# Four-layer causal ALiBi transformer with a top-2 mixture-of-experts branch

A Trainium2 kernel in raw Bass, and a series of changes to it. Each change is traced through the code, then its result is given.

Each engine runs its own instruction stream, and counting semaphores with thresholds that grow with the layer index l order the streams. Per layer, the kernel normalizes xr, projects queries, keys and values, and splits queries and keys into three bfloat16 parts staged through DRAM. It then runs eight attention units of four heads, computing one unit's maxima while the previous unit's exponentials and value products run. Two dense experts of the gated branch are interleaved with the layer's start and accumulate into acc, and the feed-forward block runs after the output projection. All matmul results share the eight banks of one PSUM tensor PS, so each bank passes between the tensor engine and its readers by semaphore waits.

## The inputs

The reference program's inputs, by name, type and shape:

~~~text
L0_attn_x: float32 [2, 1024, 128]
L0_attn_in_proj_w: float32 [4, 384, 128]
L0_attn_in_proj_b: float32 [4, 384]
L0_attn_out_proj_w: float32 [4, 128, 128]
L0_attn_out_proj_b: float32 [4, 128]
L0_attn_ffn1_w: float32 [4, 512, 128]
L0_attn_ffn1_b: float32 [4, 512]
L0_attn_ffn2_w: float32 [4, 128, 512]
L0_attn_ffn2_b: float32 [4, 128]
L0_attn_ln1_w: float32 [4, 128]
L0_attn_ln1_b: float32 [4, 128]
L0_attn_ln2_w: float32 [4, 128]
L0_attn_ln2_b: float32 [4, 128]
L0_attn_final_w: float32 [128]
L0_attn_final_b: float32 [128]
L0_ffn_router_w: float32 [128, 8]
L0_ffn_router_b: float32 [8]
L0_ffn_w1: float32 [8, 128, 512]
L0_ffn_b1: float32 [8, 512]
L0_ffn_w2: float32 [8, 512, 128]
L0_ffn_b2: float32 [8, 128]
~~~

## The kernel

This version passes the check below.

~~~python
from contextlib import ExitStack
import concourse.bass as bass
from concourse import mybir
F32 = mybir.dt.float32
BF16 = mybir.dt.bfloat16
U32 = mybir.dt.uint32
ALU = mybir.AluOpType
ACT = mybir.ActivationFunctionType
AXX = mybir.AxisListType.X
ds = bass.ds
B, T, D, L, H, F, E = 2, 1024, 128, 4, 16, 512, 8
P = 128
HD = D // H
NT = B * T // P
TB = T // P
G = 4
UN = B * H // G
FT = F // P
ROWS = 64
MROW = 56
EPS = 1e-5
QSCALE = float(HD) ** -0.5
Q_PARTS = (0, 0, 1, 0, 2, 1)
K_PARTS = (0, 1, 0, 2, 0, 1)
P1_GROUPS = []
for _i in range(TB):
    for _c in range(1 if _i < 4 else 2):
        P1_GROUPS.append((_i, _c, 512 * _c, min(512, P * (_i + 1) - 512 * _c)))
P1N = G * len(P1_GROUPS)
T_AFTER = 3
P2_JOBS = [(qh, kt, max(512 * qh, P * kt), 512 * (qh + 1) - max(512 * qh, P * kt))
           for qh in range(2) for kt in range(4 * (qh + 1))]
JOBN = len(P2_JOBS)
JOB_AFTER = (3, 4, 4, 5, 6, 6, 7, 8, 8, 9, 10, 11)
CH = 12
def p1_places(with_turn):
    places = {}
    pos = 0
    for g in range(len(P1_GROUPS)):
        if with_turn and g == T_AFTER:
            places["turn"] = pos
            pos += 1
        for h in range(G):
            places[G * g + h] = pos
            pos += 1
    return places
def build(nc, x, cA, rA, cB, moe, router_w, rb_b2, fin, ident, identb, iota, m1, m2, kcon, qcon, out):
    with ExitStack() as ctx:
        def sb(name, shape, dt=F32):
            return ctx.enter_context(nc.sbuf_tensor(name, shape, dt))
        def sem(name):
            return ctx.enter_context(nc.semaphore(name))
        def dram(name, shape, dt=F32):
            return nc.dram_tensor(name, shape, dt, kind="Internal").ap()
        PS = ctx.enter_context(nc.psum_tensor("PS", [P, 8, 512], F32))
        kst = dram("kst", [B, H, ROWS, T], BF16)
        qst = dram("qst", [B, H, ROWS, T], BF16)
        onum = dram("onum", [UN, G * HD, T])
        oden = dram("oden", [UN * G, T])
        orec = dram("orec", [UN * G, T])
        idf = sb("idf", [P, P])
        idb = sb("idb", [P, P], BF16)
        io8 = sb("io8", [P, E])
        mk1 = sb("mk1", [P, 2, P], BF16)
        mk2 = sb("mk2", [P, 2, P], BF16)
        mhalf = sb("mhalf", [P, TB])
        rw = sb("rw", [P, E])
        rb = sb("rb", [P, E])
        b2e = sb("b2e", [E, D])
        finw = sb("finw", [P, 2, D])
        wA = sb("wA", [P, 3 * D + 4])
        wV = sb("wV", [P, D])
        wR = sb("wR", [P, 2, D])
        wB = sb("wB", [P, D + 2])
        NW = 2 * F + FT
        wE = [sb(f"wE{i}", [P, NW]) for i in range(3)]
        xin = sb("xin", [P, NT, D])
        xr = sb("xr", [P, NT, D])
        acc = sb("acc", [P, NT, D])
        xc = sb("xc", [P, NT, D])
        xn0T = sb("xn0T", [P, B, T])
        xnT = sb("xnT", [P, B, T])
        st = sb("st", [P, 2, TB, 6])
        mv = sb("mv", [P, 2, TB, 2])
        ve = sb("ve", [P, 2, TB])
        rstd = sb("rstd", [P, 2, TB])
        lg = sb("lg", [P, NT, E])
        v8 = sb("v8", [P, NT, E])
        i8 = sb("i8", [P, NT, E], U32)
        i8f = sb("i8f", [P, NT, E])
        gd = sb("gd", [P, NT])
        ge = sb("ge", [P, NT])
        g1 = sb("g1", [P, NT])
        g2 = sb("g2", [P, NT])
        eq = sb("eq", [P, 2, NT, E])
        gate = sb("gate", [P, NT, E])
        gT = sb("gT", [E, NT * P])
        x32 = sb("x32", [P, B, 2, T])
        OT = x32[:, :, 0, :]
        rT = x32[:, :, 1, :]
        parts = sb("parts", [P, 3, B, 2, T], BF16)
        vsb = sb("vsb", [P, UN, TB, G * HD])
        vbuf = sb("vbuf", [P, 2, TB, G, 32])
        Kop = sb("Kop", [P, 2, 2, T], BF16)
        Qop = sb("Qop", [P, 2, 2, T], BF16)
        mx = sb("mx", [P, 2, TB, G, 2])
        negm = sb("negm", [P, 2, TB, G])
        mres = sb("mres", [P, 2, TB, G])
        mp = sb("mp", [P, 2, TB, G, 3], BF16)
        mrow = sb("mrow", [G * 3, 2, T], BF16)
        PR = sb("PR", [P, 4, 2, 512])
        osb = sb("osb", [P, 2, 512])
        den = sb("den", [P, 2, P])
        hb = sb("hb", [P, 2, FT, 512])
        gcur = sb("gcur", [P, 2, NT])
        names = """c_const c_x c_wA c_wB c_stg0 c_stg1 c_con c_den c_rec c_OT c_out
            s_lnst s_lnag s_lnve s_lnrs s_lnxc s_lnT s_lnev
            s_ms s_lgp s_lg s_v8 s_i8 s_gd s_ge s_g s_gate s_gTp s_gT s_a0p s_a0
            s_qk s_q32 s_v s_vev s_hi s_r s_mid s_lo s_bias
            s_p1 s_p1m s_negm s_mpool s_turn s_mrow s_vb
            s_s2 s_exp s_pv s_oev s_rc s_onT s_wo s_woev
            s_h s_gelu s_y s_yev s_fin""".split()
        S = {n: sem(n) for n in names}
        c_ldl = [sem(f"c_ldl{i}") for i in range(2)]
        c_ldr = [sem(f"c_ldr{i}") for i in range(2)]
        c_m = [sem(f"c_m{i}") for i in range(2)]
        c_o = [sem(f"c_o{i}") for i in range(2)]
        s_gc = sem("s_gc")
        passed = sem("passed")
        c_stg = [S["c_stg0"], S["c_stg1"]]
        ODMA = 16 * 5
        CR_EXP, CR_PV, CR_OEV, CR_GELU, CR_Y, CR_YEV, CR_M = 2, 2, 1, 4, 2, 4, 1
        block = ctx.enter_context(nc.Block())
        kcov = kcon.rearrange("h r t -> h (r t)")
        qcov = qcon.rearrange("h r t -> h (r t)")
        xv = x.rearrange("b (t p) d -> p (b t) d", p=P)
        ov = out.rearrange("b (t p) d -> p (b t) d", p=P)
        kun = kst.rearrange("b (g a j) r t -> (b g) (j r) a t", a=2, j=2)
        qun = qst.rearrange("b (g a j) r t -> (b g) (j r) a t", a=2, j=2)
        stage_places, first_places = p1_places(True), p1_places(False)
        turn_bank = 5 + stage_places["turn"] % 3
        TURN = PS[:, turn_bank, :].bitcast(BF16)[0:3 * G, :]
        def wait_apart(eng, semaphore, value):
            eng.wait_ge(semaphore, value)
            eng.sem_inc(passed, 1)
        @block.sync
        def _(sp):
            for h in range(2):
                sp.dma_start(xin[:, TB * h:TB * h + TB, :], xv[:, TB * h:TB * h + TB, :]).then_inc(S["c_x"], 16)
            for dst, src in ((idf[:, :], ident), (idb[:, :], identb), (io8[:, :], iota), (mk1[:, :, :], m1),
                             (mk2[:, :, :], m2), (rw[:, :], router_w),
                             (rb[:, :], rb_b2[0:1, 0:E].to_broadcast([P, E])),
                             (b2e[:, :], rb_b2[1:1 + E, :]),
                             (finw[:, :, :], fin.unsqueeze(0).to_broadcast([P, 2, D]))):
                sp.dma_start(dst, src).then_inc(S["c_const"], 16)
            for b in range(B):
                for dst, src in ((kst, kcov), (qst, qcov)):
                    sp.dma_start(dst[b, :, 6 * HD:ROWS, :].rearrange("h r t -> h (r t)"), src)\
                        .then_inc(S["c_con"], 16)
            sp.wait_ge(S["c_con"], 64)
            def load(u, U, par, half):
                c = (c_ldl, c_ldr)[half][par]
                cols = slice(512 * half, 512 * half + 512)
                sp.dma_start(Qop[:, par, :, cols], qun[ds(u, 1), :, :, cols].rearrange("u p a t -> (u p) a t"))\
                    .then_inc(c, 16)
                sp.dma_start(Kop[:, par, :, cols], kun[ds(u, 1), :, :, cols].rearrange("u p a t -> (u p) a t"))\
                    .then_inc(c, 16)
            def minus_max(U, par):
                sp.wait_ge(S["s_mrow"], U + 1 + CR_M)
                for h in range(G):
                    sp.dma_start(Qop[64 * (h % 2) + MROW:64 * (h % 2) + MROW + 3, par, h // 2, :],
                                 mrow[3 * h:3 * h + 3, par, :]).then_inc(c_m[par], 16)
            def outputs(u, U, qh):
                sp.wait_ge(S["s_oev"], 2 * U + qh + 1 + CR_OEV)
                cols = slice(512 * qh, 512 * qh + 512)
                for h in range(G):
                    sp.dma_start(onum[ds(u, 1), HD * h:HD * h + HD, cols].rearrange("u r t -> (u r) t"),
                                 osb[32 * h:32 * h + HD, qh, :]).then_inc(c_o[qh], 16)
                sp.dma_start(oden[ds(G * u, G), cols], osb[HD:P:32, qh, :]).then_inc(c_o[qh], 16)
            def stage(l, u, par, more):
                U = 8 * l + u
                minus_max(U, par)
                outputs(u, U, 0)
                if more:
                    sp.wait_ge(S["s_s2"], 24 * U + 16)
                    load(u + 2, U, par, 0)
                    sp.wait_ge(S["s_s2"], 24 * U + 24)
                    load(u + 2, U, par, 1)
                outputs(u, U, 1)
            with sp.Fori(0, L, 1) as l:
                sp.dma_start(wA[:, :], cA[ds(l, 1), :, :].rearrange("l p n -> (l p) n")).then_inc(S["c_wA"], 16)
                sp.dma_start(wV[:, :], rA[ds(l, 1), 0, :].to_broadcast([P, D])).then_inc(S["c_wA"], 16)
                for e in range(2):
                    sp.dma_start(wE[e][:, :], moe[ds(2 * l + e, 1), :, :].rearrange("l p n -> (l p) n"))\
                        .then_inc(S["c_wA"], 16)
                for b in range(B):
                    for s, stg, which in ((0, qst, Q_PARTS), (1, kst, K_PARTS)):
                        for part, done in ((0, "s_hi"), (1, "s_mid"), (2, "s_lo")):
                            sp.wait_ge(S[done], 4 * l + 2 * b + s + 1)
                            for blk in range(6):
                                if which[blk] == part:
                                    sp.dma_start(stg[b, :, HD * blk:HD * blk + HD, :], parts[:, part, b, s, :])\
                                        .then_inc(c_stg[b], 16)
                    wait_apart(sp, c_stg[b], 192 * (l + 1))
                    if b == 0:
                        for u in range(2):
                            for half in range(2):
                                load(u, 8 * l + u, u, half)
                        sp.dma_start(wB[:, :], cB[ds(l, 1), :, NW:]
                                     .rearrange("l p n -> (l p) n")).then_inc(S["c_wB"], 16)
                        sp.dma_start(wE[2][:, :], cB[ds(l, 1), :, 0:NW]
                                     .rearrange("l p n -> (l p) n")).then_inc(S["c_wB"], 16)
                        sp.dma_start(wR[:, :, :], rA[ds(l, 1), 1:3, :].to_broadcast([P, 2, D]))\
                            .then_inc(S["c_wB"], 16)
                with sp.Fori(0, UN // 2 - 1, 1) as i:
                    stage(l, 2 * i, 0, True)
                    stage(l, 2 * i + 1, 1, True)
                stage(l, UN - 2, 0, False)
                stage(l, UN - 1, 1, False)
                for qh in range(2):
                    sp.wait_ge(c_o[qh], ODMA * (8 * l + 8) + ODMA)
                for b in range(B):
                    rows = slice(UN * G // 2 * b, UN * G // 2 * (b + 1))
                    sp.dma_start(den[:, b, :], oden[rows, :].rearrange("h (c n) -> (h c) n", n=P))\
                        .then_inc(S["c_den"], 16)
                    sp.dma_start(OT[:, b, :], onum[4 * b:4 * b + 4, :, :].rearrange("u r t -> (u r) t"))\
                        .then_inc(S["c_OT"], 16)
                for b in range(B):
                    rows = slice(UN * G // 2 * b, UN * G // 2 * (b + 1))
                    sp.wait_ge(S["s_rc"], 2 * l + b + 1)
                    sp.dma_start(orec[rows, :].rearrange("h (c n) -> (h c) n", n=P), den[:, b, :])\
                        .then_inc(S["c_rec"], 16)
                sp.wait_ge(S["c_rec"], 32 * l + 32)
                for b in range(B):
                    rows = slice(UN * G // 2 * b, UN * G // 2 * (b + 1))
                    sp.dma_start(rT[:, b, :], orec[rows, :].unsqueeze(1).to_broadcast([H, HD, T]))\
                        .then_inc(S["c_OT"], 16)
            for h in range(2):
                sp.wait_ge(S["s_fin"], 4 * h + 4)
                sp.dma_start(ov[:, TB * h:TB * h + TB, :], xc[:, TB * h:TB * h + TB, :]).then_inc(S["c_out"], 16)
            sp.wait_ge(S["c_out"], 32)
        @block.gpsimd
        def _(pool):
            pool.memset(mhalf[:, :], -0.5).then_inc(S["s_ms"], 1)
            pool.memset(vbuf[:, :, :, :, :], 1.0).then_inc(S["s_ms"], 1)
            pool.memset(mx[:, :, :, :, :], -3.0e38).then_inc(S["s_ms"], 1)
            pool.wait_ge(S["s_ms"], 3)
            def rstd_of(idx, h):
                pool.wait_ge(S["s_lnve"], idx + 1)
                pool.tensor_tensor(rstd[:, h, :], ve[:, h, :], mhalf[:, :], ALU.pow).then_inc(S["s_lnrs"], 1)
            def split(l, b, s):
                n = 4 * l + 2 * b + s
                pool.wait_ge(S["s_hi"], n + 1)
                pool.tensor_tensor(x32[:, b, s, :], x32[:, b, s, :], parts[:, 0, b, s, :], ALU.subtract)\
                    .then_inc(S["s_r"], 1)
                pool.wait_ge(S["s_mid"], n + 1)
                pool.tensor_tensor(parts[:, 2, b, s, :], x32[:, b, s, :], parts[:, 1, b, s, :], ALU.subtract)\
                    .then_inc(S["s_lo"], 1)
            def add_bias(row):
                pool.tensor_tensor(xr[:, :, :], xr[:, :, :], wR[:, row:row + 1, :].to_broadcast([P, NT, D]), ALU.add)\
                    .then_inc(S["s_bias"], 1)
            def values(u, par):
                pool.tensor_copy(vbuf[:, par, :, :, 0:HD],
                                 vsb[:, ds(u, 1), :, :].rearrange("p u k (g e) -> p (u k) g e", g=G))\
                    .then_inc(S["s_vb"], 1)
            def max_parts(U, par):
                wait_apart(pool, S["s_negm"], U + 1)
                pool.tensor_copy(mp[:, par, :, :, 0], negm[:, par, :, :]).then_inc(S["s_mpool"], 1)
                pool.wait_ge(S["s_mpool"], 4 * U + 1)
                pool.tensor_tensor(mres[:, par, :, :], negm[:, par, :, :], mp[:, par, :, :, 0], ALU.subtract)\
                    .then_inc(S["s_mpool"], 1)
                wait_apart(pool, S["s_mpool"], 4 * U + 2)
                pool.tensor_copy(mp[:, par, :, :, 1], mres[:, par, :, :]).then_inc(S["s_mpool"], 1)
                pool.wait_ge(S["s_mpool"], 4 * U + 3)
                pool.tensor_tensor(mp[:, par, :, :, 2], mres[:, par, :, :], mp[:, par, :, :, 1], ALU.subtract)\
                    .then_inc(S["s_mpool"], 1)
            def stage(l, u, par):
                U = 8 * l + u
                wait_apart(pool, S["s_pv"], 12 * U + CR_PV)
                values(u + 1, 1 - par)
                max_parts(U + 1, 1 - par)
            for h in range(2):
                rstd_of(h, h)
            with pool.Fori(0, L, 1) as l:
                for h in range(2):
                    rstd_of(4 * l + 2 + h, h)
                for b in range(B):
                    for s in range(2):
                        split(l, b, s)
                wait_apart(pool, S["s_vev"], 2 * l + 2)
                values(0, 0)
                max_parts(8 * l, 0)
                pool.wait_ge(S["c_wB"], 48 * (l + 1))
                pool.wait_ge(S["s_lnxc"], 4 * l + 4)
                add_bias(0)
                with pool.Fori(0, UN // 2 - 1, 1) as i:
                    stage(l, 2 * i, 0)
                    stage(l, 2 * i + 1, 1)
                stage(l, UN - 2, 0)
                for h in range(2):
                    rstd_of(4 * l + 4 + h, h)
                pool.wait_ge(S["s_lnxc"], 4 * l + 6)
                add_bias(1)
            for h in range(2):
                rstd_of(4 * L + 2 + h, h)
        @block.scalar
        def _(act):
            act.sem_inc(S["s_exp"], CR_EXP)
            act.sem_inc(S["s_oev"], CR_OEV)
            act.sem_inc(S["s_gelu"], CR_GELU)
            act.sem_inc(S["s_mrow"], CR_M)
            def ln_out(idx, h, dst, w):
                act.wait_ge(S["s_lnT"], idx + 1)
                src = PS[:, 4 + 2 * h:6 + 2 * h, :]
                if w is None:
                    act.activation(dst[:, h, :], src, ACT.Copy).then_inc(S["s_lnev"], 1)
                else:
                    act.activation(dst[:, h, :], src, ACT.Identity, scale=w[0], bias=w[1]).then_inc(S["s_lnev"], 1)
            def gelu(l, c):
                m = CH * l + c
                for f in range(FT):
                    act.wait_ge(S["s_h"], 4 * m + f + 1)
                    if f == 0:
                        act.wait_ge(S["s_y"], m - 1 + CR_Y)
                    act.activation(hb[:, c % 2, f, :], PS[:, f, :], ACT.Gelu,
                                   bias=wE[c // 4][:, 2 * F + f:2 * F + f + 1]).then_inc(S["s_gelu"], 1)
            def turn_out(U, par):
                act.wait_ge(S["s_turn"], U + 1)
                act.activation(mrow[:, par, :], TURN, ACT.Copy).then_inc(S["s_mrow"], 1)
            def exps(U, t):
                n = P2_JOBS[t][3]
                for a in range(2):
                    c = 2 * t + a
                    act.wait_ge(S["s_s2"], 24 * U + c + 1)
                    if a == 0:
                        act.wait_ge(S["s_pv"], 12 * U + t - 1 + CR_PV)
                    act.activation(PR[:, 2 * (t % 2) + a, :, 0:n], PS[:, 2 * (c % 2):2 * (c % 2) + 2, 0:n], ACT.Exp)\
                        .then_inc(S["s_exp"], 1)
            def sums_out(U, qh):
                act.wait_ge(S["s_pv"], 12 * U + (4, 12)[qh] + CR_PV)
                act.wait_ge(c_o[qh], ODMA * U + ODMA)
                act.activation(osb[:, qh, :], PS[:, 4, :], ACT.Copy).then_inc(S["s_oev"], 1)
            def stage(l, u, par):
                U = 8 * l + u
                turn_out(U, par)
                for t in range(JOBN):
                    exps(U, t)
                    if t == 5:
                        sums_out(U, 0)
                sums_out(U, 1)
            for h in range(2):
                ln_out(h, h, xn0T, None)
            act.wait_ge(S["s_gd"], 1)
            act.activation(ge[:, :], gd[:, :], ACT.Exp).then_inc(S["s_ge"], 1)
            act.wait_ge(S["s_gTp"], 1)
            act.activation(gT[:, :], PS[0:E, 4:8, :], ACT.Copy).then_inc(S["s_gT"], 1)
            with act.Fori(0, L, 1) as l:
                act.wait_ge(S["c_wA"], 64 * (l + 1))
                for h in range(2):
                    ln_out(4 * l + 2 + h, h, xnT, (wA[:, 3 * D:3 * D + 1], wA[:, 3 * D + 1:3 * D + 2]))
                for b in range(B):
                    for s in range(2):
                        n = 4 * l + 2 * b + s
                        act.wait_ge(S["s_q32"], n + 1)
                        act.activation(parts[:, 0, b, s, :], x32[:, b, s, :], ACT.Copy).then_inc(S["s_hi"], 1)
                        act.wait_ge(S["s_r"], n + 1)
                        act.activation(parts[:, 1, b, s, :], x32[:, b, s, :], ACT.Copy).then_inc(S["s_mid"], 1)
                for c in range(8):
                    gelu(l, c)
                with act.Fori(0, UN // 2 - 1, 1) as i:
                    stage(l, 2 * i, 0)
                    stage(l, 2 * i + 1, 1)
                stage(l, UN - 2, 0)
                stage(l, UN - 1, 1)
                act.wait_ge(S["c_wB"], 48 * (l + 1))
                for h in range(2):
                    ln_out(4 * l + 4 + h, h, xnT, (wB[:, D:D + 1], wB[:, D + 1:D + 2]))
                for c in range(8, 12):
                    gelu(l, c)
        @block.tensor
        def _(pe):
            pe.sem_inc(S["s_pv"], CR_PV)
            pe.sem_inc(S["s_y"], CR_Y)
            def ln_turn(idx, h, src):
                pe.wait_ge(S["s_lnxc"], idx + 1)
                for t in range(TB):
                    last = pe.transpose(PS[:, 4 + 2 * h + t // 4, P * (t % 4):P * (t % 4) + P], src[:, TB * h + t, :],
                                        idf[:, :])
                last.then_inc(S["s_lnT"], 1)
            def expert_h(l, c, src):
                m = CH * l + c
                w = wE[c // 4]
                tok = src[:, (c % 4) // 2, 512 * (c % 2):512 * (c % 2) + 512]
                for f in range(FT):
                    pe.wait_ge(S["s_gelu"], 4 * m - 4 + f + 1 + CR_GELU)
                    pe.matmul(PS[:, f, :], w[:, P * f:P * f + P], tok, start=True, stop=True).then_inc(S["s_h"], 1)
            def expert_y(l, c):
                m = CH * l + c
                w = wE[c // 4]
                pe.wait_ge(S["s_gelu"], 4 * m + 4 + CR_GELU)
                pe.wait_ge(S["s_yev"], m + CR_YEV)
                for j in range(4):
                    for f in range(FT):
                        last = pe.matmul(PS[:, 4, P * j:P * j + P], hb[:, c % 2, f, P * j:P * j + P],
                                         w[:, F + P * f:F + P * f + P], start=(f == 0), stop=(f == FT - 1))
                last.then_inc(S["s_y"], 1)
            def p1_group(U, par, g, places):
                i, c, k0, n = P1_GROUPS[g]
                diag = P * i >= k0 and P * i < k0 + n
                for h in range(G):
                    k = G * g + h
                    pos = places[k]
                    if pos >= 3:
                        before = next(q for q, p in places.items() if p == pos - 3)
                        if before == "turn":
                            pe.wait_ge(S["s_mrow"], U - 1 + 1 + CR_M)
                        else:
                            pe.wait_ge(S["s_p1m"], P1N * U + before + 1)
                    elif "turn" in places:
                        pe.wait_ge(S["s_negm"], U)
                    a, j = h // 2, h % 2
                    bank = 5 + pos % 3
                    r = slice(ROWS * j, ROWS * j + MROW)
                    rr = slice(ROWS * j, ROWS * j + ROWS)
                    last = pe.matmul(PS[:, bank, 0:n], Qop[r, par, a, P * i:P * i + P], Kop[r, par, a, k0:k0 + n],
                                     start=True, stop=not diag)
                    if diag:
                        for cc in range(2):
                            o = n - P + 64 * cc
                            last = pe.matmul(PS[:, bank, o:o + 64], mk1[rr, cc, :], idb[rr, rr],
                                             start=False, stop=(cc == 1))
                    last.then_inc(S["s_p1"], 1)
            def operands(n, par, half):
                pe.wait_ge((c_ldl, c_ldr)[half][par], 32 * (n + 1))
            def turn(U, par, more):
                pe.wait_ge(S["s_mpool"], 4 * U + 4)
                if more:
                    pe.wait_ge(S["s_p1m"], P1N * U + P1N + 1 +
                               next(k for k, p in stage_places.items() if p == stage_places["turn"] - 3))
                for i in range(TB):
                    last = pe.transpose(TURN[:, P * i:P * i + P],
                                        mp[:, par, i, :, :].rearrange("p g c -> p (g c)"), idb[:, :])
                last.then_inc(S["s_turn"], 1)
            def p2_scores(U, par, t):
                qh, kt, q0, n = P2_JOBS[t]
                for a in range(2):
                    c = 2 * t + a
                    pe.wait_ge(S["s_exp"], 24 * U + c - 1 + CR_EXP)
                    diag = P * kt >= 512 * qh
                    for j in range(2):
                        rr = slice(ROWS * j, ROWS * j + ROWS)
                        last = pe.matmul(PS[:, 2 * (c % 2) + j, 0:n], Kop[rr, par, a, P * kt:P * kt + P],
                                         Qop[rr, par, a, q0:q0 + n], start=True, stop=not diag)
                    if diag:
                        for cc in range(2):
                            for j in range(2):
                                rr = slice(ROWS * j, ROWS * j + ROWS)
                                last = pe.matmul(PS[:, 2 * (c % 2) + j, 64 * cc:64 * cc + 64], mk2[rr, cc, :],
                                                 idb[rr, rr], start=False, stop=(cc == 1))
                    last.then_inc(S["s_s2"], 1)
            def p2_values(U, par, t):
                qh, kt, q0, n = P2_JOBS[t]
                if t == 0:
                    pe.wait_ge(S["s_vb"], U + 1)
                if kt == 0:
                    pe.wait_ge(S["s_oev"], 2 * U + qh + CR_OEV)
                pe.wait_ge(S["s_exp"], 24 * U + 2 * t + 2 + CR_EXP)
                for h in range(G):
                    last = pe.matmul(PS[32 * h:32 * h + 32, 4, q0 - 512 * qh:512], vbuf[:, par, kt, h, :],
                                     PR[:, 2 * (t % 2) + h // 2, h % 2, 0:n],
                                     start=(kt == 0), stop=(kt == 4 * qh + 3))
                last.then_inc(S["s_pv"], 1)
            def stage(l, u, par, nth, more):
                U = 8 * l + u
                nxt = nth + par
                def jobs(g):
                    for t in range(JOBN):
                        if JOB_AFTER[t] == g:
                            if t == 0:
                                pe.wait_ge(c_m[par], 64 * (nth + 1))
                            p2_scores(U, par, t)
                            if t >= 1:
                                p2_values(U, par, t - 1)
                for g in range(len(P1_GROUPS)):
                    if g == T_AFTER:
                        turn(U, par, more)
                    if more:
                        if g == 0:
                            operands(nxt, 1 - par, 0)
                        if g == 4:
                            operands(nxt, 1 - par, 1)
                        p1_group(U + 1, 1 - par, g, stage_places)
                    jobs(g)
                p2_values(U, par, JOBN - 1)
            pe.wait_ge(S["c_const"], 16 * 9)
            for h in range(2):
                ln_turn(h, h, xr)
            pe.wait_ge(S["s_lnev"], 2)
            for t in range(NT):
                last = pe.matmul(PS[:, 4, E * t:E * t + E], xn0T[:, t // TB, P * (t % TB):P * (t % TB) + P], rw[:, :],
                                 start=True, stop=True)
            last.then_inc(S["s_lgp"], 1)
            pe.wait_ge(S["s_gate"], 1)
            for t in range(NT):
                last = pe.transpose(PS[0:E, 4 + t // 4, P * (t % 4):P * (t % 4) + P], gate[:, t, :], idf[:, :])
            last.then_inc(S["s_gTp"], 1)
            pe.wait_ge(S["s_gT"], 1)
            for t in range(NT):
                last = pe.matmul(PS[:, t // 4, P * (t % 4):P * (t % 4) + P], gT[:, P * t:P * t + P], b2e[:, :],
                                 start=True, stop=True)
            last.then_inc(S["s_a0p"], 1)
            pe.wait_ge(S["s_a0"], 1)
            with pe.Fori(0, L, 1) as l:
                for h in range(2):
                    ln_turn(4 * l + 2 + h, h, xc)
                pe.wait_ge(S["c_wA"], 64 * (l + 1))
                for b in range(B):
                    pe.wait_ge(S["s_lnev"], 4 * l + 3 + b)
                    for s in range(2):
                        if b == 1:
                            pe.wait_ge(S["s_q32"], 4 * l + s + 1)
                        for n in range(2):
                            last = pe.matmul(PS[:, 2 * s + n, :], wA[:, D * s:D * s + D],
                                             xnT[:, b, 512 * n:512 * n + 512], start=True, stop=True)
                        last.then_inc(S["s_qk"], 1)
                    for t in range(TB):
                        last = pe.matmul(PS[:, 4 + 2 * b + t // 4, P * (t % 4):P * (t % 4) + P],
                                         xnT[:, b, P * t:P * t + P], wA[:, 2 * D:3 * D], start=True, stop=True)
                    last.then_inc(S["s_v"], 1)
                pe.wait_ge(S["s_vev"], 2 * l + 2)
                pe.wait_ge(S["s_q32"], 4 * l + 4)
                expert_h(l, 0, xn0T)
                for c in range(1, 4):
                    expert_h(l, c, xn0T)
                    expert_y(l, c - 1)
                operands(4 * l, 0, 0)
                for c in range(4, 8):
                    expert_h(l, c, xn0T)
                    for g in range(3 * (c - 4), 3 * (c - 4) + 3):
                        if g == 4:
                            operands(4 * l, 0, 1)
                        p1_group(8 * l, 0, g, first_places)
                    expert_y(l, c - 1)
                expert_y(l, 7)
                wait_apart(pe, S["s_yev"], 12 * l + 8 + CR_YEV)
                with pe.Fori(0, UN // 2 - 1, 1) as i:
                    stage(l, 2 * i, 0, 4 * l + i, True)
                    stage(l, 2 * i + 1, 1, 4 * l + i, True)
                stage(l, UN - 2, 0, 4 * l + 3, True)
                stage(l, UN - 1, 1, 4 * l + 3, False)
                pe.wait_ge(S["s_oev"], 16 * l + 16 + CR_OEV)
                pe.wait_ge(S["c_wB"], 48 * (l + 1))
                for b in range(B):
                    pe.wait_ge(S["s_onT"], 2 * l + b + 1)
                    for t in range(TB):
                        last = pe.matmul(PS[:, 2 * b + t // 4, P * (t % 4):P * (t % 4) + P],
                                         OT[:, b, P * t:P * t + P], wB[:, 0:D], start=True, stop=True)
                    last.then_inc(S["s_wo"], 1)
                for h in range(2):
                    ln_turn(4 * l + 4 + h, h, xc)
                pe.wait_ge(S["s_lnev"], 4 * l + 5)
                expert_h(l, 8, xnT)
                for c in range(9, 12):
                    if c == 10:
                        pe.wait_ge(S["s_lnev"], 4 * l + 6)
                    expert_h(l, c, xnT)
                    expert_y(l, c - 1)
                expert_y(l, 11)
        @block.vector
        def _(dve):
            dve.sem_inc(S["s_yev"], CR_YEV)
            for qh in range(2):
                dve.sem_inc(c_o[qh], ODMA)
            def ln_stats(idx, h, src, dst):
                for t in range(TB):
                    last = dve.bn_stats(st[:, h, t, :], src[:, TB * h + t, :])
                last.then_inc(S["s_lnst"], 1)
                wait_apart(dve, S["s_lnst"], idx + 1)
                for t in range(TB):
                    last = dve.bn_aggr(mv[:, h, t, :], st[:, h, t, :])
                last.then_inc(S["s_lnag"], 1)
                dve.wait_ge(S["s_lnag"], idx + 1)
                dve.tensor_scalar(ve[:, h, :], mv[:, h, :, 1], EPS, None, ALU.add).then_inc(S["s_lnve"], 1)
            def ln_apply(idx, h, src, dst):
                dve.wait_ge(S["s_lnrs"], idx + 1)
                for t in range(TB):
                    last = dve.tensor_scalar(dst[:, TB * h + t, :], src[:, TB * h + t, :], mv[:, h, t, 0:1],
                                             rstd[:, h, t:t + 1], ALU.subtract, ALU.mult)
                last.then_inc(S["s_lnxc"], 1)
            def expert_out(l, c):
                m = CH * l + c
                dve.wait_ge(S["s_y"], m + 1 + CR_Y)
                if c < 8:
                    dve.wait_ge(S["s_yev"], m - 3 + CR_YEV)
                    for j in range(4):
                        t = 4 * (c % 4) + j
                        last = dve.scalar_tensor_tensor(out=acc[:, t, :], in0=PS[:, 4, P * j:P * j + P],
                                                        scalar=gcur[:, c // 4, t:t + 1], in1=acc[:, t, :],
                                                        op0=ALU.mult, op1=ALU.add)
                else:
                    t = 4 * (c % 4)
                    last = dve.tensor_tensor(xr[:, t:t + 4, :], PS[:, 4, :].rearrange("p (t d) -> p t d", t=4),
                                             xr[:, t:t + 4, :], ALU.add)
                last.then_inc(S["s_yev"], 1)
            def maxima(U, par, g):
                i, c, k0, n = P1_GROUPS[g]
                for h in range(G):
                    k = G * g + h
                    dve.wait_ge(S["s_p1"], P1N * U + k + 1)
                    bank = 5 + places[k] % 3
                    dve.tensor_reduce(mx[:, par, i, h, c:c + 1], PS[:, bank, 0:n], AXX, ALU.max)\
                        .then_inc(S["s_p1m"], 1)
            def neg_max(U, par):
                dve.wait_ge(S["s_p1m"], P1N * U + P1N)
                dve.tensor_reduce(negm[:, par, :, :], mx[:, par, :, :, :], AXX, ALU.max, negate=True)\
                    .then_inc(S["s_negm"], 1)
            for h in range(2):
                dve.wait_ge(S["c_x"], 16 * 2)
                ln_stats(h, h, xin, xr)
                ln_apply(h, h, xin, xr)
            dve.wait_ge(S["c_const"], 16 * 9)
            dve.wait_ge(S["s_lgp"], 1)
            dve.tensor_tensor(lg[:, :, :], PS[:, 4, 0:NT * E].rearrange("p (t e) -> p t e", e=E),
                              rb[:, :].unsqueeze(1).to_broadcast([P, NT, E]), ALU.add).then_inc(S["s_lg"], 1)
            dve.wait_ge(S["s_lg"], 1)
            for t in range(NT):
                last = dve.max(v8[:, t, :], lg[:, t, :])
            last.then_inc(S["s_v8"], 1)
            dve.wait_ge(S["s_v8"], 1)
            dve.tensor_tensor(gd[:, :], v8[:, :, 1], v8[:, :, 0], ALU.subtract).then_inc(S["s_gd"], 1)
            for t in range(NT):
                last = dve.max_index(i8[:, t, :], v8[:, t, :], lg[:, t, :])
            last.then_inc(S["s_i8"], 1)
            dve.wait_ge(S["s_i8"], 1)
            dve.tensor_copy(i8f[:, :, :], i8[:, :, :]).then_inc(S["s_g"], 1)
            dve.wait_ge(S["s_ge"], 1)
            dve.tensor_scalar(gd[:, :], ge[:, :], 1.0, None, ALU.add).then_inc(S["s_g"], 1)
            dve.wait_ge(S["s_g"], 2)
            dve.reciprocal(g1[:, :], gd[:, :]).then_inc(S["s_g"], 1)
            for k in range(2):
                dve.tensor_tensor(eq[:, k, :, :], io8[:, :].unsqueeze(1).to_broadcast([P, NT, E]),
                                  i8f[:, :, k:k + 1].to_broadcast([P, NT, E]), ALU.is_equal).then_inc(S["s_g"], 1)
            dve.wait_ge(S["s_g"], 5)
            dve.tensor_tensor(g2[:, :], ge[:, :], g1[:, :], ALU.mult).then_inc(S["s_g"], 1)
            dve.tensor_tensor(eq[:, 0, :, :], eq[:, 0, :, :], g1[:, :].unsqueeze(2).to_broadcast([P, NT, E]), ALU.mult)\
                .then_inc(S["s_g"], 1)
            dve.wait_ge(S["s_g"], 7)
            dve.tensor_tensor(eq[:, 1, :, :], eq[:, 1, :, :], g2[:, :].unsqueeze(2).to_broadcast([P, NT, E]), ALU.mult)\
                .then_inc(S["s_g"], 1)
            dve.wait_ge(S["s_g"], 8)
            dve.tensor_tensor(gate[:, :, :], eq[:, 0, :, :], eq[:, 1, :, :], ALU.add).then_inc(S["s_gate"], 1)
            dve.wait_ge(S["s_a0p"], 1)
            dve.tensor_copy(acc[:, :, :], PS[:, 0:4, :].rearrange("p b (t d) -> p (b t) d", d=D))\
                .then_inc(S["s_a0"], 1)
            dve.wait_ge(S["s_a0"], 1)
            dve.wait_ge(S["s_gate"], 1)
            dve.wait_ge(S["s_ms"], 3)
            with dve.Fori(0, L, 1) as l:
                for h in range(2):
                    if h == 0:
                        dve.wait_ge(S["s_yev"], 12 * l + CR_YEV)
                    ln_stats(4 * l + 2 + h, h, xr, xc)
                    ln_apply(4 * l + 2 + h, h, xr, xc)
                dve.wait_ge(S["c_wA"], 64 * (l + 1))
                for b in range(B):
                    for s in range(2):
                        n = 4 * l + 2 * b + s
                        dve.wait_ge(S["s_qk"], n + 1)
                        dve.tensor_scalar(x32[:, b, s, :], PS[:, 2 * s:2 + 2 * s, :].rearrange("p a n -> p (a n)"),
                                          wA[:, 3 * D + 2 + s:3 * D + 3 + s], QSCALE if s == 0 else 1.0,
                                          ALU.add, ALU.mult).then_inc(S["s_q32"], 1)
                    dve.wait_ge(S["s_v"], 2 * l + b + 1)
                    for a in range(2):
                        last = dve.tensor_tensor(
                            vsb[:, 4 * b:4 * b + 4, 4 * a:4 * a + 4, :].rearrange("p g k e -> p k g e"),
                            PS[:, 4 + 2 * b + a, :].rearrange("p (k g e) -> p k g e", k=4, g=4),
                            wV[:, :].rearrange("p (o g e) -> p o g e", o=1, g=4).to_broadcast([P, 4, 4, G * HD]),
                            ALU.add)
                    last.then_inc(S["s_vev"], 1)
                dve.tensor_copy(gcur[:, :, :], gate[:, :, ds(2 * l, 2)].rearrange("p t e -> p e t")).then_inc(s_gc, 1)
                dve.wait_ge(s_gc, l + 1)
                places = first_places
                for c in range(3):
                    expert_out(l, c)
                for c in range(4, 8):
                    for g in range(3 * (c - 4), 3 * (c - 4) + 3):
                        maxima(8 * l, 0, g)
                    expert_out(l, c - 1)
                neg_max(8 * l, 0)
                expert_out(l, 7)
                places = stage_places
                def stage(u, par):
                    for g in range(len(P1_GROUPS)):
                        maxima(8 * l + u + 1, 1 - par, g)
                    neg_max(8 * l + u + 1, 1 - par)
                with dve.Fori(0, UN // 2 - 1, 1) as i:
                    stage(2 * i, 0)
                    stage(2 * i + 1, 1)
                stage(UN - 2, 0)
                dve.wait_ge(S["c_den"], 32 * l + 32)
                for b in range(B):
                    dve.reciprocal(den[:, b, :], den[:, b, :]).then_inc(S["s_rc"], 1)
                dve.wait_ge(S["c_OT"], 64 * l + 64)
                for b in range(B):
                    dve.tensor_tensor(OT[:, b, :], OT[:, b, :], rT[:, b, :], ALU.mult).then_inc(S["s_onT"], 1)
                dve.wait_ge(S["s_bias"], 2 * l + 1)
                for b in range(B):
                    dve.wait_ge(S["s_wo"], 2 * l + b + 1)
                    dve.tensor_tensor(xr[:, TB * b:TB * b + TB, :],
                                      PS[:, 2 * b:2 * b + 2, :].rearrange("p a (t d) -> p (a t) d", d=D),
                                      xr[:, TB * b:TB * b + TB, :], ALU.add).then_inc(S["s_woev"], 1)
                for h in range(2):
                    dve.wait_ge(S["s_woev"], 2 * l + h + 1)
                    ln_stats(4 * l + 4 + h, h, xr, xc)
                    ln_apply(4 * l + 4 + h, h, xr, xc)
                dve.wait_ge(S["s_bias"], 2 * l + 2)
                for c in range(8, 12):
                    expert_out(l, c)
            dve.wait_ge(S["s_yev"], 12 * L + CR_YEV)
            for h in range(2):
                ln_stats(4 * L + 2 + h, h, xr, xc)
                ln_apply(4 * L + 2 + h, h, xr, xc)
                dve.wait_ge(S["s_lnxc"], 4 * L + 3 + h)
                o = xc[:, TB * h:TB * h + TB, :]
                for k, (other, op) in enumerate(((finw[:, 0:1, :].to_broadcast([P, TB, D]), ALU.mult),
                                                 (finw[:, 1:2, :].to_broadcast([P, TB, D]), ALU.add),
                                                 (xin[:, TB * h:TB * h + TB, :], ALU.add),
                                                 (acc[:, TB * h:TB * h + TB, :], ALU.add))):
                    dve.tensor_tensor(o, o, other, op).then_inc(S["s_fin"], 1)
                    dve.wait_ge(S["s_fin"], 4 * h + k + 1)
def bf16_parts(a, n=3):
    import ml_dtypes
    import numpy as np
    out = []
    r = np.asarray(a, np.float64)
    for _ in range(n):
        p = r.astype(np.float32).astype(ml_dtypes.bfloat16)
        out.append(p)
        r = r - p.astype(np.float64)
    return out
def constants():
    import ml_dtypes
    import numpy as np
    bf = ml_dtypes.bfloat16
    big = -1.0e30
    r = np.arange(64)
    m1 = np.zeros((2, 64, 2, P), np.float32)
    m2 = np.zeros((2, 64, 2, P), np.float32)
    for c in range(2):
        pos = 64 * c + r[:, None]
        m1[:, :, c, :] = np.where(pos > np.arange(P)[None, :], big, 0.0)
        m2[:, :, c, :] = np.where(np.arange(P)[None, :] > pos, big, 0.0)
    kcon = np.zeros((H, 16, T), bf)
    qcon = np.zeros((H, 16, T), bf)
    slopes = (2.0 ** (-0.5 * np.arange(1, H + 1))).astype(np.float32)
    for h in range(H):
        pos = slopes[h].astype(np.float64) * np.arange(T)
        for i, part in enumerate(bf16_parts(pos)):
            kcon[h, i] = part
        for i, part in enumerate(bf16_parts(-pos)):
            qcon[h, 3 + i] = part
        qcon[h, 0:3] = 1.0
        kcon[h, 3:6] = 1.0
        kcon[h, 8:11] = 1.0
    return dict(ident=np.eye(P, dtype=np.float32), identb=np.eye(P).astype(bf),
                iota=np.tile(np.arange(E, dtype=np.float32), (P, 1)),
                m1=m1.reshape(P, 2, P).astype(bf), m2=m2.reshape(P, 2, P).astype(bf),
                kcon=kcon.reshape(H, 16, T), qcon=qcon.reshape(H, 16, T))
def kernel(**inputs):
    import numpy as _np
    import concourse.bacc as _bacc
    from concourse import mybir as _mybir
    from concourse.bass_utils import run_bass_kernel_spmd as _run
    a = {k.replace("L0_attn_", "a_").replace("L0_ffn_", "m_"): _np.asarray(v) for k, v in inputs.items()}
    cat = _np.concatenate
    def col(v):
        return v[..., None]
    def tiles(w):
        n = w.shape[0]
        return w.reshape(n, FT, P, D).transpose(0, 2, 1, 3).reshape(n, P, FT * D)
    bi = a["a_in_proj_b"]
    layout = dict(
        x=a["a_x"],
        cA=cat([a["a_in_proj_w"].transpose(0, 2, 1), col(a["a_ln1_w"]), col(a["a_ln1_b"]),
                col(bi[:, 0:D]), col(bi[:, D:2 * D])], axis=2),
        rA=_np.stack([bi[:, 2 * D:], a["a_out_proj_b"], a["a_ffn2_b"]], axis=1),
        cB=cat([a["a_ffn1_w"].transpose(0, 2, 1), tiles(a["a_ffn2_w"].transpose(0, 2, 1)),
                a["a_ffn1_b"].reshape(L, FT, P).transpose(0, 2, 1),
                a["a_out_proj_w"].transpose(0, 2, 1), col(a["a_ln2_w"]), col(a["a_ln2_b"])], axis=2),
        moe=cat([a["m_w1"], tiles(a["m_w2"]), a["m_b1"].reshape(E, FT, P).transpose(0, 2, 1)], axis=2),
        router_w=a["m_router_w"],
        rb_b2=cat([_np.pad(a["m_router_b"], (0, D - E))[None], a["m_b2"]], axis=0),
        fin=_np.stack([a["a_final_w"], a["a_final_b"]]),
    )
    layout.update(constants())
    nc = _bacc.Bacc("TRN2", target_bir_lowering=False, num_devices=1)
    arrays, args = {}, {}
    for name, v in layout.items():
        v = _np.ascontiguousarray(v)
        arrays[f"in_{name}"] = v
        args[name] = nc.dram_tensor(f"in_{name}", v.shape, _mybir.dt.from_np(v.dtype), kind="ExternalInput").ap()
    args["out"] = nc.dram_tensor("out_0", (B, T, D), _mybir.dt.float32, kind="ExternalOutput").ap()
    build(nc, **args)
    r = _run(nc, [arrays], core_ids=[0])
    return r.results[0]["out_0"]
~~~

## The check

Each version is built for the chip and then run in the instruction-level simulator with its race detector on. The run must end, and the outputs must be finite and agree with the reference within bounds. A version can fail by a data race (a PSUM bank conflict among them), a semaphore race, a deadlock, NaN or inf, wrong values, a read of memory that it has not written, or a refusal by the build. The simulator fills memory that was never written with NaN and refuses most reads of bytes that still belong to an earlier tile.

## Change 1, to the kernel above

~~~diff
--- before.py
+++ after.py
@@ -311,7 +311,7 @@
             act.sem_inc(S["s_mrow"], CR_M)
             def ln_out(idx, h, dst, w):
                 act.wait_ge(S["s_lnT"], idx + 1)
-                src = PS[:, 4 + 2 * h:6 + 2 * h, :]
+                src = PS[:, 2 * h:2 * h + 2, :]
                 if w is None:
                     act.activation(dst[:, h, :], src, ACT.Copy).then_inc(S["s_lnev"], 1)
                 else:
@@ -384,7 +384,7 @@
             def ln_turn(idx, h, src):
                 pe.wait_ge(S["s_lnxc"], idx + 1)
                 for t in range(TB):
-                    last = pe.transpose(PS[:, 4 + 2 * h + t // 4, P * (t % 4):P * (t % 4) + P], src[:, TB * h + t, :],
+                    last = pe.transpose(PS[:, 2 * h + t // 4, P * (t % 4):P * (t % 4) + P], src[:, TB * h + t, :],
                                         idf[:, :])
                 last.then_inc(S["s_lnT"], 1)
             def expert_h(l, c, src):
@@ -520,11 +520,11 @@
                         if b == 1:
                             pe.wait_ge(S["s_q32"], 4 * l + s + 1)
                         for n in range(2):
-                            last = pe.matmul(PS[:, 2 * s + n, :], wA[:, D * s:D * s + D],
+                            last = pe.matmul(PS[:, 4 + 2 * s + n, :], wA[:, D * s:D * s + D],
                                              xnT[:, b, 512 * n:512 * n + 512], start=True, stop=True)
                         last.then_inc(S["s_qk"], 1)
                     for t in range(TB):
-                        last = pe.matmul(PS[:, 4 + 2 * b + t // 4, P * (t % 4):P * (t % 4) + P],
+                        last = pe.matmul(PS[:, 2 * b + t // 4, P * (t % 4):P * (t % 4) + P],
                                          xnT[:, b, P * t:P * t + P], wA[:, 2 * D:3 * D], start=True, stop=True)
                     last.then_inc(S["s_v"], 1)
                 pe.wait_ge(S["s_vev"], 2 * l + 2)
@@ -666,14 +666,14 @@
                     for s in range(2):
                         n = 4 * l + 2 * b + s
                         dve.wait_ge(S["s_qk"], n + 1)
-                        dve.tensor_scalar(x32[:, b, s, :], PS[:, 2 * s:2 + 2 * s, :].rearrange("p a n -> p (a n)"),
+                        dve.tensor_scalar(x32[:, b, s, :], PS[:, 4 + 2 * s:6 + 2 * s, :].rearrange("p a n -> p (a n)"),
                                           wA[:, 3 * D + 2 + s:3 * D + 3 + s], QSCALE if s == 0 else 1.0,
                                           ALU.add, ALU.mult).then_inc(S["s_q32"], 1)
                     dve.wait_ge(S["s_v"], 2 * l + b + 1)
                     for a in range(2):
                         last = dve.tensor_tensor(
                             vsb[:, 4 * b:4 * b + 4, 4 * a:4 * a + 4, :].rearrange("p g k e -> p k g e"),
-                            PS[:, 4 + 2 * b + a, :].rearrange("p (k g e) -> p k g e", k=4, g=4),
+                            PS[:, 2 * b + a, :].rearrange("p (k g e) -> p k g e", k=4, g=4),
                             wV[:, :].rearrange("p (o g e) -> p o g e", o=1, g=4).to_broadcast([P, 4, 4, G * HD]),
                             ALU.add)
                     last.then_inc(S["s_vev"], 1)
~~~

The change moves the layer-norm transposes and the value projection to PS banks 0 to 3, and the query and key projections to banks 4 to 7, with their readers. Two things are to be checked: whether every expert_h call that follows ln_turn writes a PS bank only after ln_out has read it, and whether the value matmuls overwrite banks 0 to 3 only after ln_out has read them.

PE runs `ln_turn(4 * l + 4 + h, h, xc)` for both h, then `pe.wait_ge(S["s_lnev"], 4 * l + 5)`, then `expert_h(l, 8, xnT)`. s_lnev rises once per ln_out, so 4l+5 covers index 4l+4, the reader of banks 0 and 1. Index 4l+5 reads banks 2 and 3, and PE waits for it only at c = 10.

expert_h writes `PS[:, f, :]` for f = 0 to 3. With m = 12l+8 its s_gelu thresholds are 4m+1 to 4m+4, all reached by gelu(l, 7), which ScalarE runs before these ln_outs. At f = 2 PE therefore writes bank 2 while the second ln_out may read it. The Trainium skill, "PSUM — Partial Sum Buffer", says such a pair is not arbitrated. The earlier `expert_h(l, 0, xn0T)` is safe, since PE has then passed s_lnev at 4l+4.

The value matmuls of batch b write bank `2 * b + t // 4` after `pe.wait_ge(S["s_lnev"], 4 * l + 3 + b)`. That counts index 4l+2+b, the reader of those two banks, so this place holds. Bank 2 before chunk 8 remains a race.

Verdict: it fails with a data race.

Result: the version failed with a data race.

~~~text
PsumBankConflict: PSUM bank conflict (core 0): Activation READ(PS) and the earlier PE WRITE(PS) both use PSUM bank 2, partitions 0-31, and nothing orders them: the earlier instruction is PE instruction #2539 and engine Activation is only synchronized with PE instructions through #2536. Two engines may not access one 2048-byte PSUM bank within the same 32-partition quadrant at the same time, reads included and whether or not their bytes overlap (here partitions 0-127 on PE and 0-127 on Activation): the bank is one single-ported RAM per partition and the hardware does not arbitrate. On trn2 the NEFF runs to completion and NRT reports TRAINIUM_NC_ERROR_TYPE_PSUM_COLLISION (NRT_EXEC_COMPLETED_WITH_ERR, code 1004), a colliding read can return corrupted data and a colliding Activation or DVE write is mostly dropped; measured for every pairing of a PE write, an Activation read or write and a DVE read or write in one block, clean across quadrants and across banks. Order the two with a semaphore wait, or put them on different banks. (neuron-cc's scheduler fences such pairs, in a pass concourse does not run; Tile serializes the accesses to each PSUM bank.)
[cut]
~~~

## Change 2, to the kernel above

~~~diff
--- before.py
+++ after.py
@@ -542,14 +542,14 @@
                         p1_group(8 * l, 0, g, first_places)
                     expert_y(l, c - 1)
                 expert_y(l, 7)
-                wait_apart(pe, S["s_yev"], 12 * l + 8 + CR_YEV)
+                pe.wait_ge(S["s_yev"], 12 * l + 8 + CR_YEV)
                 with pe.Fori(0, UN // 2 - 1, 1) as i:
                     stage(l, 2 * i, 0, 4 * l + i, True)
                     stage(l, 2 * i + 1, 1, 4 * l + i, True)
                 stage(l, UN - 2, 0, 4 * l + 3, True)
                 stage(l, UN - 1, 1, 4 * l + 3, False)
                 pe.wait_ge(S["s_oev"], 16 * l + 16 + CR_OEV)
-                pe.wait_ge(S["c_wB"], 48 * (l + 1))
+                pe.wait_ge(S["c_wB"], 32 * (l + 1))
                 for b in range(B):
                     pe.wait_ge(S["s_onT"], 2 * l + b + 1)
                     for t in range(TB):
~~~

The change replaces the tensor engine's wait_apart on s_yev with a plain wait_ge and lowers its c_wB threshold before the output projection from 48 to 32 per layer. Two things are to be checked: whether the current layer's wB has landed before the matmuls on OT read it, and whether the s_yev wait still holds back the first stage's writes to PS bank 4 without the passed increment.

Three loads per layer, wB, `wE[2]` and wR, each add 16 to c_wB. A threshold of `32 * (l + 1)` does not single out wB: at l = 2 it is 96, which layers 0 and 1 alone supply. Another chain decides. Pool executes `pool.wait_ge(S["c_wB"], 48 * (l + 1))` before its stage loop, and only the full count passes. Its first stage then runs values(1, 1), which makes s_vb 8l+2, since each layer calls values eight times. PE's p2_values for U = 8l+1 waits `pe.wait_ge(S["s_vb"], U + 1)`, the same 8l+2, before the projection. So wB has landed when the matmuls on OT read it, and `wE[2]` has landed for chunk 8.

s_yev starts at CR_YEV = 4 and rises once per expert_out, so 12l+8+4 is reached when expert_out(l, 7) has read bank 4. The plain wait keeps that threshold in PE's stream ahead of the stage loop, whose first bank 4 write is p2_values at t = 0. passed is only incremented and no line waits on it, so the ordering stands.

Verdict: it passes the check.

Result: the version passed the check.

## Change 3, to the kernel above

~~~diff
--- before.py
+++ after.py
@@ -311,7 +311,7 @@
             act.sem_inc(S["s_mrow"], CR_M)
             def ln_out(idx, h, dst, w):
                 act.wait_ge(S["s_lnT"], idx + 1)
-                src = PS[:, 4 + 2 * h:6 + 2 * h, :]
+                src = PS[:, 2 * h:2 * h + 2, :]
                 if w is None:
                     act.activation(dst[:, h, :], src, ACT.Copy).then_inc(S["s_lnev"], 1)
                 else:
~~~

The change makes ln_out read PS banks 2h and 2h+1 instead of 4+2h and 5+2h, and edits nothing else. Two things are to be checked: whether the banks that ln_out reads are the banks that ln_turn fills before it raises s_lnT, and whether every other write to PS banks 0 to 3 is ordered against the ln_out reads.

ln_turn still transposes into `PS[:, 4 + 2 * h + t // 4, P * (t % 4):P * (t % 4) + P]`, which is banks 4 and 5 for h = 0 and 6 and 7 for h = 1. Its last transpose raises s_lnT. ln_out waits for that count and then reads banks 0 and 1, or 2 and 3. The semaphore announces other banks than those that are read.

The first call is `ln_out(h, h, xn0T, None)` at h = 0, before the layer loop. No instruction has written banks 0 to 3 by then. PE's first write there is the product with b2e, behind `pe.wait_ge(S["s_gT"], 1)`, and ScalarE raises s_gT only after both preamble ln_outs. The read takes PSUM that the kernel has not yet written; on a chip it would fetch leftover contents into xn0T.

Within the layers, PE passes s_lnev at 4l+3 and writes the b = 0 keys to banks 2 and 3 while index 4l+3 may still read them. That unordered pair is a second fault, but the preamble read precedes every layer.

Verdict: it reads memory that it has not written, or goes out of bounds.

Result: the version read memory that it had not written, or went out of bounds.

~~~text
RuntimeError: Attempt to read data for psum tensor PS (id: 1) accessed memory that's uninitialized
~~~

## Change 4, on top of change 2

~~~diff
--- before.py
+++ after.py
@@ -524,7 +524,7 @@
                                              xnT[:, b, 512 * n:512 * n + 512], start=True, stop=True)
                         last.then_inc(S["s_qk"], 1)
                     for t in range(TB):
-                        last = pe.matmul(PS[:, 4 + 2 * b + t // 4, P * (t % 4):P * (t % 4) + P],
+                        last = pe.matmul(PS[:, 2 * b + t // 4, P * (t % 4):P * (t % 4) + P],
                                          xnT[:, b, P * t:P * t + P], wA[:, 2 * D:3 * D], start=True, stop=True)
                     last.then_inc(S["s_v"], 1)
                 pe.wait_ge(S["s_vev"], 2 * l + 2)
@@ -542,7 +542,7 @@
                         p1_group(8 * l, 0, g, first_places)
                     expert_y(l, c - 1)
                 expert_y(l, 7)
-                pe.wait_ge(S["s_yev"], 12 * l + 8 + CR_YEV)
+                wait_apart(pe, S["s_yev"], 12 * l + 8 + CR_YEV)
                 with pe.Fori(0, UN // 2 - 1, 1) as i:
                     stage(l, 2 * i, 0, 4 * l + i, True)
                     stage(l, 2 * i + 1, 1, 4 * l + i, True)
~~~

The change moves the value projection's matmul outputs to PS banks 2b and 2b+1 and restores wait_apart on s_yev before the tensor engine's stage loop. Two things are to be checked: whether the vector engine fills vsb from the banks that these matmuls write, and whether the matmuls write PS banks 0 to 3 only after the query and key results there have been read into x32.

The vector engine fills vsb from `PS[:, 4 + 2 * b + a, :]`, banks 4 to 7. The value matmuls now write `PS[:, 2 * b + t // 4, P * (t % 4):P * (t % 4) + P]`, banks 0 to 3. Banks 4 to 7 still hold the transposes from ln_turn, so vsb would receive those plus wV, which are wrong values.

For b = 0 PE computes the queries into banks 0 and 1, raises s_qk to 4l+1, computes the keys into banks 2 and 3, and goes straight on to the value matmuls, of which t = 0 to 3 write bank 0. The wait on s_q32 stands under `if b == 1:`, so none is taken here. The vector engine's tensor_scalar for s = 0 starts on s_qk at 4l+1 and reads banks 0 and 1 into x32. Nothing orders this read against the value matmuls in bank 0, on all partitions.

That tensor_scalar precedes the vsb additions in the vector engine's stream, and wrong values show only in the finished outputs. The unordered access to bank 0 is therefore met first.

Verdict: it fails with a data race.

Result: the version failed with a data race.

~~~text
PsumBankConflict: PSUM bank conflict (core 0): DVE READ(PS) and the earlier PE WRITE(PS) both use PSUM bank 0, partitions 0-31, and nothing orders them: the earlier instruction is PE instruction #88 and engine DVE is only synchronized with PE instructions through #82. Two engines may not access one 2048-byte PSUM bank within the same 32-partition quadrant at the same time, reads included and whether or not their bytes overlap (here partitions 0-127 on PE and 0-127 on DVE): the bank is one single-ported RAM per partition and the hardware does not arbitrate. On trn2 the NEFF runs to completion and NRT reports TRAINIUM_NC_ERROR_TYPE_PSUM_COLLISION (NRT_EXEC_COMPLETED_WITH_ERR, code 1004), a colliding read can return corrupted data and a colliding Activation or DVE write is mostly dropped; measured for every pairing of a PE write, an Activation read or write and a DVE read or write in one block, clean across quadrants and across banks. Order the two with a semaphore wait, or put them on different banks. (neuron-cc's scheduler fences such pairs, in a pass concourse does not run; Tile serializes the accesses to each PSUM bank.)
[cut]
~~~
